# Post-norm latent attention layer followed by a capacity-routed mixture-of-experts feed-forward

A Trainium2 kernel in raw Bass, and a series of changes to it. Each change is traced through the code, then its result is given.

The kernel gives each engine its own instruction stream, and the streams are ordered only by counted semaphores. Attention runs over 16 batches in pairs: Pool splits Q and K into high and low parts, the sync engine stores and reloads them, the tensor engine forms scores, ScalarE takes exponentials, and the vector engine takes maxima and normalises. Each attention result is added to its rows, centred by Pool into `xc`, copied to `xc_all`, and scaled once all batches are done. A 12-step search then finds a threshold per expert, and for each of 8 experts Pool gathers 1024 tokens, the tensor engine and ScalarE run the two layers with Gelu between, the vector engine applies the gate, and Pool scatters with addition. Large buffers are reused: `hT` also holds `hot_b` and `hits`, and `y_out` lies over `v_ones`.

## The inputs

The reference program's inputs, by name, type and shape:

~~~text
L0_attn_x: float32 [16, 256, 128]
L0_attn_Wq: float32 [128, 128]
L0_attn_bq: float32 [128]
L0_attn_Wl: float32 [128, 32]
L0_attn_bl: float32 [32]
L0_attn_Wk: float32 [32, 128]
L0_attn_bk: float32 [128]
L0_attn_Wv: float32 [32, 128]
L0_attn_bv: float32 [128]
L0_attn_Wo: float32 [128, 128]
L0_attn_bo: float32 [128]
L0_ffn_Wg: float32 [128, 8]
L0_ffn_W1: float32 [8, 128, 512]
L0_ffn_b1: float32 [8, 512]
L0_ffn_W2: float32 [8, 512, 128]
L0_ffn_b2: float32 [8, 128]
~~~

## The kernel

This version passes the check below. Parts that the changes do not touch are left out, as marked.

~~~python
from contextlib import ExitStack
import concourse.bass as bass
from concourse import mybir
P = 128
ALU = mybir.AluOpType
ACT = mybir.ActivationFunctionType
AX = mybir.AxisListType.X
F32 = mybir.dt.float32
F32R = mybir.dt.float32r
BF16 = mybir.dt.bfloat16
F16 = mybir.dt.float16
I32 = mybir.dt.int32
U32 = mybir.dt.uint32
BATCHES, SEQ, D = 16, 256, 128
HEADS, DH, LATENT = 16, 8, 32
EXPERTS, FF = 8, 512
TOKENS = BATCHES * SEQ
CAPACITY = TOKENS * 2 // EXPERTS
TILES = TOKENS // P
PAIRS = BATCHES // 2
NPART = TILES * EXPERTS
SCALE = DH ** -0.5
EPS = 1e-5
NR = NG = 4
TERMS = 3
GATED = D + EXPERTS
CHUNKS = CAPACITY // P
SEARCH_STEPS = 12
FBLK = FF // P
ID_BASE = TOKENS // 2
PREP_AT = {0: "xT", 2: "latent", 3: "k", 4: "q", 6: "v"}
MAX_AT = {1: "max3", 5: "max0", 9: "max1", 13: "max2"}
TAIL_AT = {7: "norm0", 8: "norm1", 10: "oT", 11: "y", 14: "xcT", 15: "logits"}
def half_jobs(prep, this, nxt, tail):
    jobs = {}
    if prep:
        jobs.update(PREP_AT)
    jobs.update({s: j for s, j in MAX_AT.items() if (this if j == "max3" else nxt)})
    if tail:
        jobs.update(TAIL_AT)
    return sorted(jobs.items())
PROLOGUE = [j for j in PREP_AT.values()] + ["max0", "max1", "max2"]
FIRST = [half_jobs(True, True, True, False), half_jobs(False, True, True, True)]
MIDDLE = [half_jobs(True, True, True, True), half_jobs(False, True, True, True)]
LAST = [half_jobs(False, True, True, True), half_jobs(False, True, False, True)]
N_FIRST, N_MIDDLE, N_LAST = (sum(len(h) for h in b) for b in (FIRST, MIDDLE, LAST))
BASE_FIRST = len(PROLOGUE)
BASE_MIDDLE = BASE_FIRST + N_FIRST
BASE_LAST = BASE_MIDDLE + (PAIRS - 2) * N_MIDDLE
BASE_END = BASE_LAST + N_LAST
class Half:
    def __init__(self, n, side, first=False, last=False):
        self.n, self.side, self.b = n, side, 2 * n + side
        self.prep = side == 0 and not last
# ... lines 55 to 64 left out
        self.after = (side + 1) % 2
        self.after_pair = n + side
    def number(self, job):
        return next(i for j, i in self.jobs.values() if j == job)
    def number_in_side_0(self, job):
        return self.pair_base + [j for _, j in self.pair_jobs].index(job)
def passed(engine, waits):
    engine.sem_inc(waits, 1)
def run_pairs(engine, body):
    for side in range(2):
        body(Half(0, side, first=True))
    with engine.Fori(1, PAIRS - 1) as n:
        for side in range(2):
            body(Half(n, side))
    for side in range(2):
        body(Half(PAIRS - 1, side, last=True))
def post_ln_layer(nc, x, Wq, bq, Wl, bl, Wk, bk, Wv, bv, Wo, bo, Wg, W1, b1, W2, b2, out):
    with ExitStack() as ctx:
        def sb(name, shape, dt=F32):
            return ctx.enter_context(nc.sbuf_tensor(name, shape, dt))
        def psum(name, shape):
            return ctx.enter_context(nc.psum_tensor(name, shape, F32))
        def sem(name):
            return ctx.enter_context(nc.semaphore(name))
        q_split = nc.dram_tensor("q_split", [BATCHES, NR, TERMS, DH, NG, SEQ], F32, kind="Internal").ap()
        k_split = nc.dram_tensor("k_split", [BATCHES, NR, TERMS, DH, NG, SEQ], F32, kind="Internal").ap()
        x1_table = nc.dram_tensor("x1_table", [TOKENS, GATED], F32, kind="Internal").ap()
        summed = nc.dram_tensor("summed", [TOKENS, D], F32, kind="Internal").ap()
        token_list = nc.dram_tensor("token_list", [EXPERTS, CAPACITY], U32, kind="Internal").ap()
# ... lines 94 to 142 left out
        k_second_in = [sem(f"k_second_in{s}") for s in range(2)]
        shift_in = [sem(f"shift_in{r}") for r in range(NR)]
        first_full, first_free = sem("first_full"), sem("first_free")
        second_full, exp_done = sem("second_full"), sem("exp_done")
        v_ready, pv_done, o_copied = sem("v_ready"), sem("pv_done"), sem("o_copied")
        den_done, stats_done, mv_done = sem("den_done"), sem("stats_done"), sem("mv_done")
        pool_waits, act_waits, dve_waits = sem("pool_waits"), sem("act_waits"), sem("dve_waits")
        shift_ones, indices_set, own, own_loop = sem("shift_ones"), sem("indices_set"), sem("own"), sem("own_loop")
        var_kept, centred, xc_kept = sem("var_kept"), sem("centred"), sem("xc_kept")
        lg = sb("lg", [P, TILES, EXPERTS])
        lgT = sb("lgT", [P, 2 * P])
        abs_col, abs_row, bound = sb("abs_col", [P, 1]), sb("abs_row", [1, 1]), sb("bound", [1, 1])
        steps3, lo, thr = sb("steps3", [P, 3]), sb("lo", [P, 1]), sb("thr", [P, 3])
        one23 = sb("one23", [P, 3])
        counts = sb("counts", [P, 3])
        above, n_above = sb("above", [P, 3]), sb("n_above", [P, 1])
        lo_hi, bounds = sb("lo_hi", [P, 2, EXPERTS]), sb("bounds", [P, 2, EXPERTS])
        hi_col = sb("hi_col", [P, 1])
        part_i, col_i = sb("part_i", [P, 2], I32), sb("col_i", [P, 2, P], I32)
        part_f = sb("part_f", [P, 2])
        same_e, same_eb = sb("same_e", [P, P]), sb("same_eb", [P, P], BF16)
# ... lines 164 to 172 left out
        iota32_i, iota32 = sb("iota32_i", [P, 32], I32), sb("iota32", [P, 32])
        token_i, token_id = sb("token_i", [P, TILES], I32), sb("token_id", [P, TILES])
        hot_a = probs[:].bitcast(F16).rearrange("p a b -> p (a b)").rearrange("p (t e s) -> p t e s", t=TILES, e=EXPERTS)
        hT = sb("hT", [P, 2, FBLK, 512])
        hot_b = hT[:].bitcast(F16).rearrange("p a b c -> p (a b c)").rearrange("p (t e s) -> p t e s", t=TILES, e=EXPERTS)
        picked, index = sb("picked", [P, 2, 32], U32), sb("index", [P, EXPERTS, CHUNKS], U32)
        hits = hT[:, 0, 0:3, 0:P].bitcast(BF16)
        index_now = sb("index_now", [P, 2, CHUNKS], U32)
        w1_buf, w2_buf = sb("w1_buf", [P, 2, FF]), sb("w2_buf", [P, 2, FBLK, D])
        taken = sb("taken", [P, 2, CHUNKS, GATED])
        takenT = kq_full
        y_sum = sb("y_sum", [P, 2, 4, D])
        y_out = v_ones[:].rearrange("p s j h c -> p (s j h c)").rearrange("p (s k d) -> p s k d", s=2, k=CHUNKS)
# ... lines 186 to 208 left out
        N_WEIGHTS = 12
        @block.sync
        def _(sp):
# ... lines 212 to 219 left out
            def store_split(pair):
                for cut, parts, dram in ((k_cut, (k_hi, k_lo, k_hi), k_split), (q_cut, (q_hi, q_hi, q_lo), q_split)):
                    sp.wait_ge(cut, pair + 1)
                    for side in range(2):
                        for t, part in enumerate(parts):
                            sp.dma_start(dram[2 * pair + side, :, t].rearrange("r d g i -> r (d g) i"),
                                         part[:, side * SEQ:(side + 1) * SEQ].bitcast(F32)).then_inc(split_stored, 16)
            def load_k(batch, side, buf, done):
                for r in range(NR):
                    sp.dma_start(buf[32 * r + DH:32 * r + 32, side].rearrange("p g i -> p (g i)").bitcast(F32),
                                 k_split[batch, r].rearrange("t d g i -> (t d) (g i)")).then_inc(done[side], 16)
            def load_q(batch, side, r):
                sp.dma_start(q_stack[32 * r + DH:32 * r + 32, side, r].rearrange("p g i -> p (g i)").bitcast(F32),
                             q_split[batch, r].rearrange("t d g i -> (t d) (g i)")).then_inc(q_in[r], 16)
            def load_shift(number, side, r):
                sp.wait_ge(job_free, number + 1)
                sp.dma_start(q_stack[32 * r:32 * r + 1, side, r].rearrange("p g i -> p (g i)").bitcast(F32),
                             shift_t[:, r, :].bitcast(F32)).then_inc(shift_in[r], 16)
            STORES = 16 * 2 * 2 * TERMS
            sp.wait_ge(shift_ones, NR)
            sp.wait_ge(consts_set, 6)
            store_split(0)
            sp.wait_ge(split_stored, STORES)
            for side in range(2):
                load_k(side, side, k_first, k_first_in)
                for r in range(NR):
                    if side:
                        sp.wait_ge(q_in[r], 16)
# ... lines 248 to 270 left out
            def load_expert(e, side):
                sp.dma_start(w1_buf[:, side], W1[e]).then_inc(w_in[side], 16)
                sp.dma_start(w2_buf[:, side], W2[e].rearrange("(c f) h -> f c h", f=P)).then_inc(w_in[side], 16)
# ... lines 274 to 284 left out
            with sp.Fori(1, EXPERTS // 2) as n:
                for side in range(2):
                    sp.wait_ge(down_full, 4 * (n - 1) + 2 * (side + 1))
                    load_expert(2 * n + side, side)
            for side in range(2):
                sp.wait_ge(added[side], 16 * CHUNKS * EXPERTS // 2)
            QT = TILES // 4
# ... lines 292 to 294 left out
                sp.wait_ge(f_done, QT * (q + 1))
                sp.dma_start(out_rows[:, q * QT:(q + 1) * QT], xc_all[:, q * QT:(q + 1) * QT]).then_inc(f_out, 16)
            sp.wait_ge(f_out, 64)
        @block.gpsimd
        def _(pool):
            g = nc.gpsimd
            g.memset(ident[:], 0.0).then_inc(hi_done, 1)
            pool.wait_ge(hi_done, 1)
            g.affine_select(out=ident[:], in_=ident[:], compare_op=ALU.not_equal, fill=1.0, base=0,
                            pattern=[[-1, P]], channel_multiplier=1).then_inc(consts_set, 1)
            g.memset(ones[:], 1.0).then_inc(consts_set, 1)
            g.memset(eps_col[:], EPS).then_inc(consts_set, 1)
            g.memset(q_stack[:].bitcast(F32), 0.0).then_inc(consts_set, 1)
            g.memset(k_first[:].bitcast(F32), 0.0).then_inc(consts_set, 1)
            g.memset(k_second[:].bitcast(F32), 0.0).then_inc(hi_done, 1)
            g.memset(v_ones[:], 0.0).then_inc(hi_done, 1)
            pool.wait_ge(hi_done, 3)
            g.memset(v_ones[:, :, :, :, DH:DH + 1], 1.0).then_inc(consts_set, 1)
            def split(pair, k_number, q_number):
                for full, hi, lo_, number, done, half_ in (
                        (k_full, k_hi, k_lo, k_number, k_cut, 0), (q_full, q_hi, q_lo, q_number, q_cut, 1)):
                    pool.wait_ge(job_free, number + 1)
                    if type(pair) is not int or pair > 0:
                        pool.wait_ge(split_stored, 16 * 2 * 2 * TERMS * pair)
                        passed(pool, pool_waits)
                    g.tensor_copy(hi[:], full).then_inc(hi_done, 1)
                    pool.wait_ge(hi_done, 3 + 2 * pair + half_ + 1)
                    g.tensor_tensor(lo_[:], full, hi[:].bitcast(F32), ALU.subtract).then_inc(done, 1)
            def copy_v(batch, side):
                passed(pool, pool_waits)
                src = v_stage[:, 2 * side:2 * side + 2].rearrange("p j (h d) -> p j h d", h=HEADS)
                g.tensor_copy(v_ones[:, side, :, :, 0:DH], src).then_inc(v_ready, 1)
            def copy_x(pair):
                g.tensor_copy(x_pair[:], rows[:, bass.ds(4 * pair, 4), 0:D]).then_inc(x_copied, 1)
            def centre(batch):
                pool.wait_ge(mv_done, 2 * batch + 2)
                if not (type(batch) is int and batch == 0):
                    pool.wait_ge(xc_kept, batch)
                passed(pool, pool_waits)
                for i in range(2):
                    g.tensor_scalar(xc[:, i], resid[:, i], mean_var[:, i, 0:1], None, ALU.subtract).then_inc(centred, 1)
                pool.wait_ge(centred, 2 * batch + 2)
                passed(pool, pool_waits)
                g.tensor_copy(xc_all[:, bass.ds(2 * batch, 2)], xc[:]).then_inc(xc_kept, 1)
            g.iota(part_i[:], pattern=[[0, 2]], base=0, channel_multiplier=1).then_inc(indices_set, 1)
            g.iota(col_i[:, 0], pattern=[[0, 16], [1, EXPERTS]], base=0, channel_multiplier=0).then_inc(indices_set, 1)
            g.iota(col_i[:, 1], pattern=[[1, 16], [0, EXPERTS]], base=0, channel_multiplier=0).then_inc(indices_set, 1)
            g.iota(iota32_i[:], pattern=[[1, 32]], base=0, channel_multiplier=0).then_inc(indices_set, 1)
            g.iota(token_i[:], pattern=[[P, TILES]], base=-ID_BASE, channel_multiplier=1).then_inc(indices_set, 1)
            for j in range(3):
                g.memset(one23[:, j:j + 1], j + 1.0).then_inc(indices_set, 1)
            g.memset(ones_b[:], 1.0).then_inc(indices_set, 1)
            pool.wait_ge(indices_set, 9)
            g.affine_select(out=upper_b[:], in_=ones_b[:], compare_op=ALU.is_gt, fill=0.0, base=0,
                            pattern=[[1, P]], channel_multiplier=-1).then_inc(indices_set, 1)
            pool.wait_ge(x_head_in, 32)
            copy_x(0)
# ... lines 352 to 380 left out
            def gather(n, side, again):
                e = 2 * n + side
                g.tensor_copy(index_now[:, side], index[:, bass.ds(e, 1)].rearrange("p o c -> p (o c)")).then_inc(index_set, 1)
                pool.wait_ge(index_set, e + 1)
                if again:
                    pool.wait_ge(y_made, 8 * (e - 2) + 8)
                passed(pool, pool_waits)
                for c in range(CHUNKS):
                    g.indirect_dma_start(taken[:, side, c], None, x1_table,
                                         bass.IndirectOffsetOnAxis(ap=index_now[:, side, c:c + 1], axis=0)
                                         ).then_inc(taken_in[2 * side + c // 4], 16)
            def scatter(n, side, first=False):
                e = 2 * n + side
                if not first:
                    before = 16 * CHUNKS * (n if side == 0 else n + 1)
                    pool.wait_ge(added[1 - side], before)
                for c in range(CHUNKS):
                    pool.wait_ge(y_made, 8 * e + c + 1)
                    passed(pool, pool_waits)
                    g.indirect_dma_start(summed, bass.IndirectOffsetOnAxis(ap=index_now[:, side, c:c + 1], axis=0),
                                         y_out[:, side, c], None, compute_op=ALU.add).then_inc(added[side], 16)
            gather(0, 0, False)
            gather(0, 1, False)
            with pool.Fori(1, EXPERTS // 2) as n:
                for side in range(2):
                    scatter(n - 1, side)
                    pool.wait_ge(added[side], 16 * CHUNKS * n)
                    gather(n, side, True)
            for side in range(2):
                scatter(EXPERTS // 2 - 1, side)
        @block.scalar
        def _(act):
            s = nc.scalar
            act.dma_start(rows[:, 0:4, 0:D], x_tiled[:, 0:4]).then_inc(x_head_in, 16)
            act.dma_start(rows[:, 4:TILES, 0:D], x_tiled[:, 4:TILES]).then_inc(x_rest_in, 16)
            act.dma_start(b2_row[:], b2.rearrange("e h -> (e h)").unsqueeze(0)).then_inc(x_head_in, 16)
            def evacuate(job, number):
                if job not in ("xT", "latent", "k", "q", "v", "oT", "xcT"):
                    return
                act.wait_ge(job_full, number + 1)
                if job == "xT":
                    ins = s.copy(xT[:], ps_job[:])
# ... lines 423 to 434 left out
                ins.then_inc(job_free, 1)
            act.wait_ge(weights_in, 16 * N_WEIGHTS)
            act.wait_ge(bias_out, 1)
            for i, job in enumerate(PROLOGUE):
                evacuate(job, i)
            def half(h):
                for k in range(HEADS):
                    r, gg = divmod(k, NG)
                    head = 16 * h.b + k
                    act.wait_ge(second_full, head + 1)
                    if gg == 0 and (h.prev or r >= 2):
                        act.wait_ge(pv_done, 4 * h.b + r - 1)
                    s.activation(probs[:, 4 * (r % 2) + gg], ps_second[:, k % 2], ACT.Exp,
                                 scale=SCALE).then_inc(exp_done, 1)
                    if k in h.jobs:
                        job, number = h.jobs[k]
                        if job in ("k", "q"):
                            act.wait_ge(k_cut if job == "k" else q_cut, h.n + 1)
                        if job == "v":
                            act.wait_ge(v_ready, h.b + 2)
                        evacuate(job, number)
                    if k == 11:
                        act.wait_ge(pv_done, 4 * h.b + 2)
                        if h.prev:
                            act.wait_ge(job_full, h.number("norm1") + 1)
                        s.copy(oT_raw[:, 0:2].rearrange("p r i -> p (r i)"),
                               ps_pv[:].rearrange("p r i -> p (r i)")).then_inc(o_copied, 1)
            run_pairs(act, half)
            evacuate("oT", BASE_END + 2)
            evacuate("xcT", BASE_END + 4)
            act.wait_ge(var_kept, BATCHES)
            s.activation(rstd[:], var_all[:], ACT.Sqrt, bias=eps_col[:, 0:1]).then_inc(var_rooted, 1)
            act.wait_ge(rstd_made, 1)
            act.wait_ge(xc_kept, BATCHES)
            with act.Fori(0, TILES) as t:
                s.activation(rows[:, bass.ds(t, 1), 0:D].rearrange("p o d -> p (o d)"),
                             xc_all[:, bass.ds(t, 1)].rearrange("p o d -> p (o d)"),
                             ACT.Copy, scale=rstd[:, bass.ds(t, 1)]).then_inc(rows_scaled, 1)
            act.wait_ge(lg_made, 1)
            s.activation(rows[:, :, D:GATED], lg[:], ACT.Sigmoid).then_inc(gates_made, 1)
            with act.Fori(0, EXPERTS // 2) as n:
                for blk in range(4):
                    e = 2 * n + blk // 2
                    for f in range(FBLK):
                        act.wait_ge(up_full, 16 * n + 4 * blk + f + 1)
                        if f == 0:
                            act.wait_ge(down_full, 4 * n + blk)
                        passed(act, act_waits)
                        s.activation(hT[:, blk % 2, f], ps_first[:, f], ACT.Gelu,
                                     bias=b1_cols[:, bass.ds(FBLK * e + f, 1)]).then_inc(gelu_done, 1)
            QT = TILES // 4
            for q in range(4):
                act.wait_ge(f_averaged, QT * (q + 1))
                s.activation(f_sd[:, q * QT:(q + 1) * QT].unsqueeze(2), f_mv[:, q * QT:(q + 1) * QT, 1:2], ACT.Sqrt,
                             bias=eps_col[:, 0:1]).then_inc(f_rooted, 1)
        @block.tensor
        def _(pe):
            t_ = nc.tensor
            pe.wait_ge(weights_in, 16 * N_WEIGHTS)
            pe.wait_ge(consts_set, 2)
            pe.wait_ge(perm_done, 4)
            pe.wait_ge(x_head_in, 32)
# ... lines 497 to 501 left out
            mm.then_inc(bias_made, 1)
            def run_job(job, number, batch, tail_batch=None):
                if not (type(number) is int and number == 0):
                    pe.wait_ge(job_free, number)
                if job == "xT":
                    pe.wait_ge(x_copied, batch + 1)
                    for c in range(4):
                        mm = t_.transpose(ps_job[:, c * P:(c + 1) * P], x_pair[:, c], ident[:])
# ... lines 510 to 520 left out
                elif job.startswith("max"):
                    r = int(job[3])
                    pe.wait_ge(first_free, 8 * batch + 2 * (r + 1))
                    mm = t_.transpose(ps_job[0:2 * NG, 0:P], row_max[:, r], ident[:])
                elif job.startswith("norm"):
# ... lines 526 to 537 left out
                elif job == "xcT":
                    pe.wait_ge(centred, 2 * tail_batch + 2)
                    for i in range(2):
                        mm = t_.transpose(ps_job[:, i * P:(i + 1) * P], xc[:, i], ident[:])
# ... lines 542 to 545 left out
                mm.then_inc(job_full, 1)
            def first_pass(batch, side, pair, k, fresh):
                r, gg = divmod(k, NG)
                if k == 0:
                    pe.wait_ge(k_first_in[side], 64 * (pair + 1))
                if gg == 0:
                    pe.wait_ge(q_in[r], 16 * (batch + 1))
                tile = 8 * batch + k // 2
                if k % 2 == 0 and not (fresh and k < 4):
# ... lines 555 to 559 left out
                if k % 2:
                    mm.then_inc(first_full, 1)
            def pv(batch, side, r):
                for j in range(2):
                    for gg in range(NG):
                        mm = t_.matmul(ps_pv[32 * gg:32 * gg + 32, r % 2], v_ones[:, side, j, NR * r + gg],
                                       probs[:, 4 * (r % 2) + gg, j * SEQ:(j + 1) * SEQ],
                                       start=(j == 0), stop=(j == 1), tile_position=(0, 32 * gg))
                mm.then_inc(pv_done, 1)
# ... lines 569 to 619 left out
            def dve_step(n=1):
                dv[0] += n
                pe.wait_ge(dve_a, dv[0])
# ... lines 623 to 630 left out
            with pe.Fori(0, SEARCH_STEPS) as n:
                pe.wait_ge(counted, 3 * n + 3)
                t_.matmul(ps_pv[:, 0, 0:3], same_e[:], counts[:], start=True, stop=True).then_inc(totalled, 1)
            dve_step()
            t_.matmul(ps_job[:, 0:2 * EXPERTS], ones[:], lo_hi[:].rearrange("p a e -> p (a e)"), start=True,
# ... lines 636 to 664 left out
            def turn(n, blk):
                side, hb = divmod(blk, 2)
                pe.wait_ge(taken_in[blk], 64 * (n + 1))
                if not (type(n) is int and n == 0 and blk == 0):
                    pe.wait_ge(turned_copied, 4 * n + blk)
                for c in range(4):
                    mm = t_.transpose(ps_job[:, c * P:(c + 1) * P], taken[:, side, 4 * hb + c, 0:D], ident[:])
                mm.then_inc(turned, 1)
            def up(n, blk):
                side = blk // 2
                if blk % 2 == 0:
                    pe.wait_ge(w_in[side], 32 * (n + 1))
                pe.wait_ge(turned_copied, 4 * n + blk + 1)
                for f in range(FBLK):
                    if not (type(n) is int and n == 0 and blk == 0):
                        pe.wait_ge(gelu_done, 16 * n + 4 * blk + f - 3)
                    t_.matmul(ps_first[:, f], w1_buf[:, side, f * P:(f + 1) * P], takenT[:, blk % 2],
                              start=True, stop=True).then_inc(up_full, 1)
            def down(n, blk, early):
                side = blk // 2
                pe.wait_ge(gelu_done, 16 * n + 4 * blk + 4)
                if not early:
                    pe.wait_ge(y_summed, 4 * n + blk - 1)
                for c in range(4):
                    for f in range(FBLK):
                        mm = t_.matmul(ps_second[:, blk % 2, c * P:(c + 1) * P], hT[:, blk % 2, f, c * P:(c + 1) * P],
                                       w2_buf[:, side, f], start=(f == 0), stop=(f == FBLK - 1))
                mm.then_inc(down_full, 1)
            pe.wait_ge(found, 1)
            for blk in range(4):
# ... lines 695 to 704 left out
                        down(n - 1, 3, False)
                    up(n, blk)
            down(EXPERTS // 2 - 1, 3, False)
        @block.vector
        def _(dve):
            v = nc.vector
            dve.wait_ge(weights_in, 16 * N_WEIGHTS)
            for nat, perm in ((wq_nat[:], wq[:]), (wk_nat[:], wk[:]), (bias_rows[:, 0], bias_perm[:, 0]),
                              (bias_rows[:, 1], bias_perm[:, 1])):
                v.tensor_copy(perm.rearrange("p (r d g) -> p r d g", r=NR, g=NG),
                              nat.rearrange("p (r g d) -> p r d g", r=NR, g=NG)).then_inc(perm_done, 1)
            dve.wait_ge(hi_done, 2)
            for r in range(NR):
                v.memset(k_second[32 * r:32 * r + 1].bitcast(F32), 1.0).then_inc(shift_ones, 1)
            dve.wait_ge(bias_made, 1)
            v.tensor_copy(bq_col[:], ps_pv[:, 0, 0:1])
            v.tensor_copy(bk_col[:], ps_pv[:, 0, 1:2])
            v.tensor_copy(b1_cols[:], ps_pv[:, 0, 32:32 + EXPERTS * FBLK])
            v.tensor_copy(b2_all[:].rearrange("p e d -> p (e d)"),
                          ps_second[:].rearrange("p a b -> p (a b)")).then_inc(bias_out, 1)
            def take_maxima(batch, k):
                r, half_ = k // 4, k // 2 % 2
                tile = 8 * batch + k // 2
                dve.wait_ge(first_full, tile + 1)
                v.tensor_reduce(row_max[:, r, 4 * half_:4 * half_ + 4],
                                ps_first[:, 2 * half_:2 * half_ + 2].rearrange("p a (i j) -> p (a i) j", i=2),
                                AX, ALU.max).then_inc(first_free, 1)
            def evacuate(job, number, batch, tail):
# ... lines 733 to 735 left out
                if job.startswith("max"):
                    r = int(job[3])
                    if not (type(batch) is int and batch == 0):
                        dve.wait_ge(shift_in[r], 16 * batch)
                    ins = v.tensor_scalar(shift_t[:, r], ps_job[0:2 * NG, 0:P], -1.0, None, ALU.mult)
                elif job.startswith("norm"):
                    i = int(job[4])
                    heads = ps_job[:].rearrange("p (h c) -> p h c", c=32)
                    v.reciprocal(den[:].unsqueeze(2), heads[:, :, DH:DH + 1]).then_inc(den_done, 1)
                    dve.wait_ge(den_done, 2 * tail + i + 1)
                    ins = v.tensor_tensor(o_nat[:, i].rearrange("p (h d) -> p h d", d=DH), heads[:, :, 0:DH],
                                          den[:].unsqueeze(2).to_broadcast([P, HEADS, DH]), ALU.mult)
                elif job == "y":
                    dve.wait_ge(centred, 2 * tail)
                    ins = v.tensor_tensor(resid[:], ps_job[:, 0:2 * D].rearrange("p (i d) -> p i d", i=2),
                                          rows[:, bass.ds(2 * tail, 2), 0:D], ALU.add)
                else:
                    ins = v.tensor_copy(logits[:, bass.ds(2 * tail, 2)],
                                        ps_job[:, 0:2 * EXPERTS].rearrange("p (i e) -> p i e", i=2))
                ins.then_inc(job_free, 1)
                if job == "y":
                    dve.wait_ge(job_free, number + 1)
                    for i in range(2):
                        v.bn_stats(stats[:, i], resid[:, i]).then_inc(stats_done, 1)
                    dve.wait_ge(stats_done, 2 * tail + 2)
                    passed(dve, dve_waits)
                    for i in range(2):
                        v.bn_aggr(mean_var[:, i], stats[:, i]).then_inc(mv_done, 1)
                    dve.wait_ge(mv_done, 2 * tail + 2)
                    v.tensor_copy(var_all[:, bass.ds(2 * tail, 2)].unsqueeze(2), mean_var[:, :, 1:2]).then_inc(var_kept, 1)
            for k in range(HEADS):
                if k % 2:
# ... lines 768 to 772 left out
            def half(h):
                for k in range(HEADS):
                    if h.nxt and k % 2:
                        take_maxima(h.b + 1, k)
                    if k == 3 and h.prev:
                        dve.wait_ge(pv_done, 4 * h.b)
                        v.tensor_copy(oT_raw[:, 2:4], ps_pv[:]).then_inc(o_copied, 1)
                    if k in h.jobs:
                        job, number = h.jobs[k]
                        evacuate(job, number, h.b if job == "max3" else h.b + 1, h.b - 1)
# ... lines 783 to 788 left out
            def for_pe(ins):
                made[0] += 1
                ins.then_inc(dve_a, 1)
                dve.wait_ge(dve_a, made[0])
            def link(ins):
                chained[0] += 1
                ins.then_inc(own, 1)
                dve.wait_ge(own, chained[0])
            read = [0]
            def from_pe():
                read[0] += 1
                dve.wait_ge(pe_a, read[0])
            dve.wait_ge(indices_set, 10)
            v.tensor_copy(iota32[:], iota32_i[:])
            v.tensor_copy(token_id[:], token_i[:])
# ... lines 804 to 824 left out
            from_pe()
            link(v.tensor_scalar(lo[:], ps_job[:, 0:1], -1.0, None, ALU.mult))
            link(v.tensor_scalar(steps3[:], one23[:], lo[:, 0:1], -0.5, ALU.mult, ALU.mult))
            with dve.Fori(0, SEARCH_STEPS) as n:
                v.tensor_scalar(thr[:], steps3[:], lo[:, 0:1], None, ALU.add).then_inc(thr_made, 1)
                dve.wait_ge(thr_made, n + 1)
                for j in range(3):
                    v.tensor_scalar(hits[:, j], lgT[:], thr[:, j:j + 1], None, ALU.is_ge, ALU.add,
                                    accum_out=counts[:, j:j + 1]).then_inc(counted, 1)
                dve.wait_ge(totalled, n + 1)
                v.tensor_scalar(above[:], ps_pv[:, 0, 0:3], CAPACITY - 0.5, None, ALU.is_ge, ALU.add,
                                accum_out=n_above[:]).then_inc(own_loop, 1)
                dve.wait_ge(own_loop, n + 1)
                v.scalar_tensor_tensor(out=lo[:], in0=n_above[:], scalar=steps3[:, 0:1], in1=lo[:],
                                       op0=ALU.mult, op1=ALU.add).then_inc(lo_made, 1)
                dve.wait_ge(lo_made, n + 1)
                v.tensor_scalar(steps3[:], steps3[:], 0.25, None, ALU.mult).then_inc(stepped, 1)
                dve.wait_ge(stepped, n + 1)
            link(v.scalar_tensor_tensor(out=hi_col[:], in0=steps3[:, 0:1], scalar=4.0, in1=lo[:],
# ... lines 844 to 884 left out
            def copy_turned(n, blk):
                dve.wait_ge(turned, 4 * n + blk + 1)
                v.tensor_copy(takenT[:, blk % 2], ps_job[:]).then_inc(turned_copied, 1)
            def gate(n, blk):
                side, hb = divmod(blk, 2)
                e = 2 * n + side
                dve.wait_ge(down_full, 4 * n + blk + 1)
                b2_rows = b2_all[:, bass.ds(e, 1)].to_broadcast([P, 4, D])
                v.tensor_tensor(y_sum[:, blk % 2], ps_second[:, blk % 2].rearrange("p (c d) -> p c d", c=4), b2_rows,
                                ALU.add).then_inc(y_summed, 1)
                dve.wait_ge(y_summed, 4 * n + blk + 1)
                if hb == 0:
                    dve.wait_ge(added[side], 16 * CHUNKS * n)
                for c in range(4):
                    ch = 4 * hb + c
                    v.tensor_scalar(y_out[:, side, ch], y_sum[:, blk % 2, c], taken[:, side, ch, bass.ds(D + e, 1)],
                                    None, ALU.mult).then_inc(y_made, 1)
            for blk in range(4):
                copy_turned(0, blk)
# ... lines 904 to 913 left out
            QT = TILES // 4
            for q in range(4):
                dve.wait_ge(f_in[q], 16)
                with dve.Fori(QT * q, QT * (q + 1)) as t:
                    row = xc_all[:, bass.ds(t, 1)].rearrange("p o d -> p (o d)")
                    v.bn_stats(f_stats[:, bass.ds(t, 1)].rearrange("p o s -> p (o s)"), row).then_inc(f_statted, 1)
                dve.wait_ge(f_statted, QT * (q + 1))
                for t in range(QT * q, QT * (q + 1)):
                    v.bn_aggr(f_mv[:, t], f_stats[:, t]).then_inc(f_averaged, 1)
            for q in range(4):
# ... lines 924 to 926 left out
                with dve.Fori(QT * q, QT * (q + 1)) as t:
                    row = xc_all[:, bass.ds(t, 1)].rearrange("p o d -> p (o d)")
                    v.tensor_scalar(row, row, f_mv[:, bass.ds(t, 1), 0:1].rearrange("p o s -> p (o s)"),
                                    f_rstd[:, bass.ds(t, 1)], ALU.subtract, ALU.mult).then_inc(f_done, 1)
_INS = ['L0_attn_x', 'L0_attn_Wq', 'L0_attn_bq', 'L0_attn_Wl', 'L0_attn_bl', 'L0_attn_Wk', 'L0_attn_bk',
        'L0_attn_Wv', 'L0_attn_bv', 'L0_attn_Wo', 'L0_attn_bo', 'L0_ffn_Wg', 'L0_ffn_W1', 'L0_ffn_b1',
        'L0_ffn_W2', 'L0_ffn_b2']
def kernel(**inputs):
# ... lines 935 to 940 left out
    for name in _INS:
        a = _np.ascontiguousarray(inputs[name])
        arrays[f"in_{name}"] = a
        args.append(nc.dram_tensor(f"in_{name}", a.shape, _mybir.dt.from_np(a.dtype), kind="ExternalInput").ap())
    out = nc.dram_tensor("out", (BATCHES, SEQ, D), F32, kind="ExternalOutput").ap()
# ... lines 946 to 948 left out
~~~

## The check

Each version is built for the chip and then run in the instruction-level simulator with its race detector on. The run must end, and the outputs must be finite and agree with the reference within bounds. A version can fail by a data race (a PSUM bank conflict among them), a semaphore race, a deadlock, NaN or inf, wrong values, a read of memory that it has not written, or a refusal by the build. The simulator fills memory that was never written with NaN and refuses most reads of bytes that still belong to an earlier tile.

## Change 1, to the kernel above

~~~diff
--- before.py
+++ after.py
@@ -68,8 +68,12 @@
         return next(i for j, i in self.jobs.values() if j == job)
     def number_in_side_0(self, job):
         return self.pair_base + [j for _, j in self.pair_jobs].index(job)
-def passed(engine, waits):
-    engine.sem_inc(waits, 1)
+def wait_counter(engine, name):
+    register = engine.alloc_register(name)
+    engine.reg_mov(register, 0)
+    return register
+def passed(engine, register):
+    engine.reg_add(register, register, 1)
 def run_pairs(engine, body):
     for side in range(2):
         body(Half(0, side, first=True))
@@ -146,15 +150,14 @@
         second_full, exp_done = sem("second_full"), sem("exp_done")
         v_ready, pv_done, o_copied = sem("v_ready"), sem("pv_done"), sem("o_copied")
         den_done, stats_done, mv_done = sem("den_done"), sem("stats_done"), sem("mv_done")
-        pool_waits, act_waits, dve_waits = sem("pool_waits"), sem("act_waits"), sem("dve_waits")
-        shift_ones, indices_set, own, own_loop = sem("shift_ones"), sem("indices_set"), sem("own"), sem("own_loop")
+        indices_set, own, own_loop = sem("indices_set"), sem("own"), sem("own_loop")
         var_kept, centred, xc_kept = sem("var_kept"), sem("centred"), sem("xc_kept")
         lg = sb("lg", [P, TILES, EXPERTS])
         lgT = sb("lgT", [P, 2 * P])
         abs_col, abs_row, bound = sb("abs_col", [P, 1]), sb("abs_row", [1, 1]), sb("bound", [1, 1])
         steps3, lo, thr = sb("steps3", [P, 3]), sb("lo", [P, 1]), sb("thr", [P, 3])
         one23 = sb("one23", [P, 3])
-        counts = sb("counts", [P, 3])
+        hits, counts = sb("hits", [P, 2 * P], BF16), sb("counts", [P, 3])
         above, n_above = sb("above", [P, 3]), sb("n_above", [P, 1])
         lo_hi, bounds = sb("lo_hi", [P, 2, EXPERTS]), sb("bounds", [P, 2, EXPERTS])
         hi_col = sb("hi_col", [P, 1])
@@ -176,7 +179,6 @@
         hT = sb("hT", [P, 2, FBLK, 512])
         hot_b = hT[:].bitcast(F16).rearrange("p a b c -> p (a b c)").rearrange("p (t e s) -> p t e s", t=TILES, e=EXPERTS)
         picked, index = sb("picked", [P, 2, 32], U32), sb("index", [P, EXPERTS, CHUNKS], U32)
-        hits = hT[:, 0, 0:3, 0:P].bitcast(BF16)
         index_now = sb("index_now", [P, 2, CHUNKS], U32)
         w1_buf, w2_buf = sb("w1_buf", [P, 2, FF]), sb("w2_buf", [P, 2, FBLK, D])
         taken = sb("taken", [P, 2, CHUNKS, GATED])
@@ -236,8 +238,7 @@
                 sp.dma_start(q_stack[32 * r:32 * r + 1, side, r].rearrange("p g i -> p (g i)").bitcast(F32),
                              shift_t[:, r, :].bitcast(F32)).then_inc(shift_in[r], 16)
             STORES = 16 * 2 * 2 * TERMS
-            sp.wait_ge(shift_ones, NR)
-            sp.wait_ge(consts_set, 6)
+            sp.wait_ge(consts_set, 7)
             store_split(0)
             sp.wait_ge(split_stored, STORES)
             for side in range(2):
@@ -298,6 +299,7 @@
         @block.gpsimd
         def _(pool):
             g = nc.gpsimd
+            pool_waits = wait_counter(pool, "pool_waits")
             g.memset(ident[:], 0.0).then_inc(hi_done, 1)
             pool.wait_ge(hi_done, 1)
             g.affine_select(out=ident[:], in_=ident[:], compare_op=ALU.not_equal, fill=1.0, base=0,
@@ -307,6 +309,10 @@
             g.memset(q_stack[:].bitcast(F32), 0.0).then_inc(consts_set, 1)
             g.memset(k_first[:].bitcast(F32), 0.0).then_inc(consts_set, 1)
             g.memset(k_second[:].bitcast(F32), 0.0).then_inc(hi_done, 1)
+            pool.wait_ge(hi_done, 2)
+            for r in range(NR):
+                last = g.memset(k_second[32 * r:32 * r + 1].bitcast(F32), 1.0)
+            last.then_inc(consts_set, 1)
             g.memset(v_ones[:], 0.0).then_inc(hi_done, 1)
             pool.wait_ge(hi_done, 3)
             g.memset(v_ones[:, :, :, :, DH:DH + 1], 1.0).then_inc(consts_set, 1)
@@ -316,7 +322,6 @@
                     pool.wait_ge(job_free, number + 1)
                     if type(pair) is not int or pair > 0:
                         pool.wait_ge(split_stored, 16 * 2 * 2 * TERMS * pair)
-                        passed(pool, pool_waits)
                     g.tensor_copy(hi[:], full).then_inc(hi_done, 1)
                     pool.wait_ge(hi_done, 3 + 2 * pair + half_ + 1)
                     g.tensor_tensor(lo_[:], full, hi[:].bitcast(F32), ALU.subtract).then_inc(done, 1)
@@ -328,8 +333,6 @@
                 g.tensor_copy(x_pair[:], rows[:, bass.ds(4 * pair, 4), 0:D]).then_inc(x_copied, 1)
             def centre(batch):
                 pool.wait_ge(mv_done, 2 * batch + 2)
-                if not (type(batch) is int and batch == 0):
-                    pool.wait_ge(xc_kept, batch)
                 passed(pool, pool_waits)
                 for i in range(2):
                     g.tensor_scalar(xc[:, i], resid[:, i], mean_var[:, i, 0:1], None, ALU.subtract).then_inc(centred, 1)
@@ -411,6 +414,7 @@
         @block.scalar
         def _(act):
             s = nc.scalar
+            act_waits = wait_counter(act, "act_waits")
             act.dma_start(rows[:, 0:4, 0:D], x_tiled[:, 0:4]).then_inc(x_head_in, 16)
             act.dma_start(rows[:, 4:TILES, 0:D], x_tiled[:, 4:TILES]).then_inc(x_rest_in, 16)
             act.dma_start(b2_row[:], b2.rearrange("e h -> (e h)").unsqueeze(0)).then_inc(x_head_in, 16)
@@ -708,14 +712,12 @@
         @block.vector
         def _(dve):
             v = nc.vector
+            dve_waits = wait_counter(dve, "dve_waits")
             dve.wait_ge(weights_in, 16 * N_WEIGHTS)
             for nat, perm in ((wq_nat[:], wq[:]), (wk_nat[:], wk[:]), (bias_rows[:, 0], bias_perm[:, 0]),
                               (bias_rows[:, 1], bias_perm[:, 1])):
                 v.tensor_copy(perm.rearrange("p (r d g) -> p r d g", r=NR, g=NG),
                               nat.rearrange("p (r g d) -> p r d g", r=NR, g=NG)).then_inc(perm_done, 1)
-            dve.wait_ge(hi_done, 2)
-            for r in range(NR):
-                v.memset(k_second[32 * r:32 * r + 1].bitcast(F32), 1.0).then_inc(shift_ones, 1)
             dve.wait_ge(bias_made, 1)
             v.tensor_copy(bq_col[:], ps_pv[:, 0, 0:1])
             v.tensor_copy(bk_col[:], ps_pv[:, 0, 1:2])
@@ -829,7 +831,7 @@
                 v.tensor_scalar(thr[:], steps3[:], lo[:, 0:1], None, ALU.add).then_inc(thr_made, 1)
                 dve.wait_ge(thr_made, n + 1)
                 for j in range(3):
-                    v.tensor_scalar(hits[:, j], lgT[:], thr[:, j:j + 1], None, ALU.is_ge, ALU.add,
+                    v.tensor_scalar(hits[:], lgT[:], thr[:, j:j + 1], None, ALU.is_ge, ALU.add,
                                     accum_out=counts[:, j:j + 1]).then_inc(counted, 1)
                 dve.wait_ge(totalled, n + 1)
                 v.tensor_scalar(above[:], ps_pv[:, 0, 0:3], CAPACITY - 0.5, None, ALU.is_ge, ALU.add,
~~~

The change counts `passed` in registers, moves the `k_second` ones to Pool, drops `shift_ones`, the `passed` in `split` and the `xc_kept` wait in `centre`, and gives `hits` one buffer of its own. Two things are to be checked: whether the three `tensor_scalar` writes of `hits` are ordered among themselves, and whether `centre` overwrites `xc` only after the previous batch's copy to `xc_all` has read it.

The three comparisons of a search step all write `hits[:]` behind one `dve.wait_ge(thr_made, n + 1)`, and the `counted` they raise is awaited by the tensor engine. Those writes are unordered. In `centre`, the remaining `mv_done` wait leads back through `dve.wait_ge(centred, 2 * tail)` to the subtractions, not to the copy into `xc_all`. That overwrite is unordered too. Both faults come after start-up.

Start-up breaks first. Behind `pool.wait_ge(hi_done, 2)` Pool issues one-row memsets at partitions 0, 32, 64 and 96, then `g.memset(v_ones[:], 0.0)` over 128 partitions, with no wait between. Q7 core k takes the k-th sixteen partitions counted from an instruction's start. Row 32 of `k_second` therefore belongs to core 0, and partitions 32-47 of `v_ones` to core 2.

The Trainium skill's GPSIMD Engine Reference page states that consecutive Pool instructions are no barrier between Q7 cores. Core 2 has no share in the one-row memset and goes ahead, so two cores can write the same sixteen partitions at once, a hazard on the chip as well.

Verdict: it fails with a data race.

Result: the version failed with a data race.

~~~text
RaceCondition: Serialization hazard (Pool instruction with Q7 core 0 writing SBUF partitions 32-47 then Pool instruction with Q7 core 2 writing SBUF partitions 32-47): the earlier instruction is Pool instruction #14 and engine Pool is only synchronized with Pool instructions through #12 when the current instruction issues; two Q7 cores both reading, or both writing, the same 16 SBUF partitions at the same time can corrupt data and hang the Pool engine (seen on trn2 hardware). Make the Pool engine wait for the earlier instruction's completion before it issues the current one.
Earlier instruction:
I-454 :  PL Memset out=[dt.float32@k_second_set+65536:[[2048, 1], [1, 2048]]] mode=Const constant=1065353216 
Current instruction:
I-457 :  PL Memset out=[dt.float32@v_ones_set:[[2048, 128], [1, 2048]]] mode=Const constant=0  update:S[hi_done]++1
~~~

## Change 2, to the kernel above

~~~diff
--- before.py
+++ after.py
@@ -746,7 +746,8 @@
                     ins = v.tensor_tensor(o_nat[:, i].rearrange("p (h d) -> p h d", d=DH), heads[:, :, 0:DH],
                                           den[:].unsqueeze(2).to_broadcast([P, HEADS, DH]), ALU.mult)
                 elif job == "y":
-                    dve.wait_ge(centred, 2 * tail)
+                    if not (type(tail) is int and tail == 0):
+                        dve.wait_ge(centred, 2 * tail)
                     ins = v.tensor_tensor(resid[:], ps_job[:, 0:2 * D].rearrange("p (i d) -> p i d", i=2),
                                           rows[:, bass.ds(2 * tail, 2), 0:D], ALU.add)
                 else:
@@ -893,7 +894,7 @@
                 v.tensor_tensor(y_sum[:, blk % 2], ps_second[:, blk % 2].rearrange("p (c d) -> p c d", c=4), b2_rows,
                                 ALU.add).then_inc(y_summed, 1)
                 dve.wait_ge(y_summed, 4 * n + blk + 1)
-                if hb == 0:
+                if hb == 0 and not (type(n) is int and n == 0):
                     dve.wait_ge(added[side], 16 * CHUNKS * n)
                 for c in range(4):
                     ch = 4 * hb + c
~~~

The change skips the `centred` wait in the `y` job when `tail` is the Python integer 0, and the `added` wait in `gate` when `n` is. Two things are to be checked: whether the first write of `resid` needs no count of `centred`, and whether the first writes of `y_out`, which shares memory with `v_ones`, are ordered after the earlier accesses without a count of `added`.

In `half`, `tail` is `h.b - 1`. There it is the integer 0 only on side 1 of `Half(0, side, first=True)`; in the `Fori` it is an expression, and in the last pair it is 13 or 14. The skipped call is `dve.wait_ge(centred, 0)`, which any count meets. `centred` protects `resid` from being overwritten before `centre` has read the previous batch, and batch 0 has no previous batch. The first write of `resid` needs no count.

In `gate`, the integer `n` of 0 makes `16 * CHUNKS * n` zero as well, so that wait held nothing either; for larger n it stays. The first `y_out` writes follow `dve.wait_ge(down_full, 4 * n + blk + 1)`. `down` waits for `gelu_done`, and ScalarE issues its Gelu only after `act.wait_ge(xc_kept, BATCHES)`.

Sixteen counts of `xc_kept` mean that all sixteen attention outputs, which the `pv` matmuls make from `v_ones`, have been added, centred and kept. The copies into `v_ones` and the reads of it are over before `y_out` is first written.

Verdict: it passes the check.

Result: the version passed the check.

## Change 3, on top of change 2

~~~diff
--- before.py
+++ after.py
@@ -472,16 +472,19 @@
                              ACT.Copy, scale=rstd[:, bass.ds(t, 1)]).then_inc(rows_scaled, 1)
             act.wait_ge(lg_made, 1)
             s.activation(rows[:, :, D:GATED], lg[:], ACT.Sigmoid).then_inc(gates_made, 1)
-            with act.Fori(0, EXPERTS // 2) as n:
+            def gelu(n, blk):
+                for f in range(FBLK):
+                    act.wait_ge(up_full, 16 * n + 4 * blk + f + 1)
+                    if f == 0 and not (type(n) is int and blk < 2):
+                        act.wait_ge(down_full, 4 * n + blk - 1)
+                    passed(act, act_waits)
+                    s.activation(hT[:, blk % 2, f], ps_first[:, f], ACT.Gelu,
+                                 bias=b1_cols[:, bass.ds(FBLK * (2 * n + blk // 2) + f, 1)]).then_inc(gelu_done, 1)
+            for blk in range(4):
+                gelu(0, blk)
+            with act.Fori(1, EXPERTS // 2) as n:
                 for blk in range(4):
-                    e = 2 * n + blk // 2
-                    for f in range(FBLK):
-                        act.wait_ge(up_full, 16 * n + 4 * blk + f + 1)
-                        if f == 0:
-                            act.wait_ge(down_full, 4 * n + blk)
-                        passed(act, act_waits)
-                        s.activation(hT[:, blk % 2, f], ps_first[:, f], ACT.Gelu,
-                                     bias=b1_cols[:, bass.ds(FBLK * e + f, 1)]).then_inc(gelu_done, 1)
+                    gelu(n, blk)
             QT = TILES // 4
             for q in range(4):
                 act.wait_ge(f_averaged, QT * (q + 1))
~~~

The change moves the `Gelu` steps into a function `gelu`, peels the first iteration, lowers the `down_full` threshold by one, and skips that wait for the first two blocks. Two things are to be checked: whether each write to an `hT` half follows the `down` that last read that half, and whether the first writes of both halves follow all earlier uses of that memory, `hot_b` included.

With m = 4n + blk, `gelu` writes half m % 2 of `hT`, whose last reader is `down` of block m - 2. `down` raises `down_full` once, on its final matmul, so block m - 2 is finished at count m - 1. The threshold `4 * n + blk - 1` equals m - 1: 1 for block 2, 2 for block 3, 3 for the first block of the loop. The Trainium skill's TensorE page states that matmuls start and end in program order, so the count covers every read of that half.

Blocks 0 and 1 have no earlier `down` on their halves and begin at `up_full` counts 1 and 5. The first `up` waits for `turned_copied` at 1, raised by `copy_turned(0, 0)`, which stands in the vector engine's stream behind the search, whose `dve.wait_ge(totalled, n + 1)` is met only after every `hits` write of the step has raised `counted`. The `turn` before it waits for 64 counts of `taken_in[0]`, so Pool has already gathered with the finished indices that `hot_b`, in lines left out above, served to build. The tensor engine's own earlier matmuls end before those of `up` end.

Every earlier use of `hT` memory is therefore complete before either first write.

Verdict: it passes the check.

Result: the version passed the check.

## Change 4, to the kernel above

~~~diff
--- before.py
+++ after.py
@@ -307,6 +307,10 @@
             g.memset(q_stack[:].bitcast(F32), 0.0).then_inc(consts_set, 1)
             g.memset(k_first[:].bitcast(F32), 0.0).then_inc(consts_set, 1)
             g.memset(k_second[:].bitcast(F32), 0.0).then_inc(hi_done, 1)
+            pool.wait_ge(hi_done, 2)
+            for r in range(NR):
+                last = g.memset(k_second[32 * r:32 * r + 1].bitcast(F32), 1.0)
+            last.then_inc(consts_set, 1)
             g.memset(v_ones[:], 0.0).then_inc(hi_done, 1)
             pool.wait_ge(hi_done, 3)
             g.memset(v_ones[:, :, :, :, DH:DH + 1], 1.0).then_inc(consts_set, 1)
@@ -316,12 +320,11 @@
                     pool.wait_ge(job_free, number + 1)
                     if type(pair) is not int or pair > 0:
                         pool.wait_ge(split_stored, 16 * 2 * 2 * TERMS * pair)
-                        passed(pool, pool_waits)
                     g.tensor_copy(hi[:], full).then_inc(hi_done, 1)
                     pool.wait_ge(hi_done, 3 + 2 * pair + half_ + 1)
                     g.tensor_tensor(lo_[:], full, hi[:].bitcast(F32), ALU.subtract).then_inc(done, 1)
             def copy_v(batch, side):
-                passed(pool, pool_waits)
+                pool.wait_ge(consts_set, 7)
                 src = v_stage[:, 2 * side:2 * side + 2].rearrange("p j (h d) -> p j h d", h=HEADS)
                 g.tensor_copy(v_ones[:, side, :, :, 0:DH], src).then_inc(v_ready, 1)
             def copy_x(pair):
~~~

The change adds Pool memsets of 1.0 to four `k_second` rows with an increment of `consts_set`, removes `passed` from `split`, and replaces it in `copy_v` by a wait for `consts_set` to reach 7. Two things are to be checked: whether the Pool and Vector writes of those `k_second` rows are ordered, and whether the `tensor_copy` in `split` starts only after its `job_free` and `split_stored` waits are met.

Pool now writes 1.0 to row 0 of `k_second` behind `pool.wait_ge(hi_done, 2)`, and the vector engine still does so behind `dve.wait_ge(hi_done, 2)`. Pool's zeroing of `k_second` raises that count and releases both. Up to there Pool has waited only for `hi_done` counts of its own memsets; the vector memsets raise `shift_ones`, for which the sync engine waits. The writes are unordered, a data race at row 0. Both values are 1.0, so on a chip this overlap alone would leave the bytes right.

A second fault is the `g.memset(v_ones[:], 0.0)` issued behind the row memsets with no wait: two Q7 cores can write partitions 32-47 at once. Row 0 is issued before it, so the first fault is met first.

In `split`, `job_free` at `number + 1` and `split_stored` at 192 per pair (12 stores of 16) still precede the `tensor_copy`; the removed `passed` only incremented a counter. `copy_v` waits for 7, and `consts_set` does get seven increments. Those places hold, and the race on `k_second` remains.

Verdict: it fails with a data race.

Result: the version failed with a data race.

~~~text
RaceCondition: Single-core race (core 0)
WRITE(k_second) without proper synchronization with prior op WRITE(k_second) which is DVE instruction #5, but this WRITE is only synchronized with DVE instructions through #0.
Prior Instruction I-3392 : DVE Memset wait:S[hi_done]>=2 out=[dt.float32@k_second_set:[[2048, 1], [1, 2048]]] mode=Const constant=1065353216  update:S[shift_ones]++1
Current Instruction I-453 :  PL Memset wait:S[hi_done]>=2 out=[dt.float32@k_second_set:[[2048, 1], [1, 2048]]] mode=Const constant=1065353216 
~~~
